# A change to a kernel

A Trainium2 kernel in raw Bass. Each change is traced through the code before it is run; then its result is given, and at the end why.

## The inputs

The reference program's inputs, by name, type and shape:

~~~text
x: float32 [128, 128, 256]
ctx_1024: float32 [128, 128, 256]
mask_1x1xSxS2_ik1: int32 [1, 1, 128, 128]
L0_attn_Wq: float32 [256, 256]
L0_attn_bq: float32 [256]
L0_attn_Wk: float32 [256, 256]
L0_attn_bk: float32 [256]
L0_attn_Wv: float32 [256, 256]
L0_attn_bv: float32 [256]
L0_attn_Wo: float32 [256, 256]
L0_attn_bo: float32 [256]
L0_xattn_wq_w: float32 [256, 256]
L0_xattn_wq_b: float32 [256]
L0_xattn_wk_w: float32 [256, 256]
L0_xattn_wk_b: float32 [256]
L0_xattn_wv_w: float32 [256, 256]
L0_xattn_wv_b: float32 [256]
L0_xattn_wo_w: float32 [256, 256]
L0_xattn_wo_b: float32 [256]
L0_ffn_W_fc: float32 [1024, 256]
L0_ffn_ln_w: float32 [1024]
L0_ffn_ln_b: float32 [1024]
L0_ffn_W_proj: float32 [256, 1024]
~~~

## The kernel

This version passes the check below. Parts that the changes do not touch are left out, as marked.

~~~python
from contextlib import ExitStack
import concourse.bass as bass
from concourse import mybir
F32, F16, BF16, I32 = mybir.dt.float32, mybir.dt.float16, mybir.dt.bfloat16, mybir.dt.int32
ALU = mybir.AluOpType
ACT = mybir.ActivationFunctionType
AX = mybir.AxisListType
P = 128
B, S, D = 128, 128, 256
H = 16
HD = D // H
F = 1024
G = 4
NG = B // G
T = G * S
KT = D // P
FT = F // P
PAIRS = H // 2
HALF = 64
# ... lines 20 to 25 stand in the diff
LN_EPS = 1e-5
GAMMA_EPS = 1e-6
MASKED = 1e-9
NEG = -1e30
HI, LO = 0, 1
SPLITS = ((HI, HI), (LO, HI), (HI, LO))
# ... lines 32 to 41 left out
class Shared:
    def __init__(self, sb):
        self.WT = sb("WT", [P, 8, 2, KT, D], F16)
        self.wfcT = sb("wfcT", [P, KT, F], F16)
        self.wpT = sb("wpT", [P, FT, D], F16)
        self.bcol = sb("bcol", [P, 4, KT])
        self.boB = sb("boB", [P, 2, D])
        self.lnwc = sb("lnwc", [P, FT])
        self.s2B = sb("s2B", [P, D])
        self.c2B = sb("c2B", [P, D])
        self.ident = sb("ident", [P, P])
        self.ident16 = sb("ident16", [P, P], F16)
        self.pick = sb("pick", [P, 2, P], BF16)
        self.mhalf = sb("mhalf", [P, G])
        self.eps = sb("eps", [P, G])
# ... lines 57 to 63 stand in the diff
    ps = lambda name, shape, dt=F32: stack.enter_context(nc.psum_tensor(name, shape, dt))
    sem = lambda name: program.enter_context(nc.semaphore(name))
    return sb, ps, sem
def wait(engine, sem, count):
    if not isinstance(count, int) or count > 0:
        engine.wait_ge(sem, count)
def decoder_layer_kernel(nc, ins, out):
    x2_dram = nc.dram_tensor("x2_scratch", (B, S, D), F32, kind="Internal").ap()
    with ExitStack() as stack:
        sb, _, _ = allocators(nc, stack, stack)
        sh = Shared(sb)
        setup(nc, stack, ins, sh)
        attention(nc, stack, ins, sh, x2_dram)
        ffn(nc, stack, sh, x2_dram, out)
# ... lines 78 to 84 stand in the diff
        fnat = sb("fnat", [P, 2, F * KT])
        neg = sb("neg", [P, 2, F * KT])
        junk = sb("junk", [P, F * KT])
        wpT32 = sb("wpT32", [P, FT, D])
        lnb_col = sb("lnb_col", [P, FT])
        bv_col = sb("bv_col", [P, 2 * KT])
        bvB = sb("bvB", [P, 2, 2 * KT, P], F16)
        lnbB = sb("lnbB", [P, FT, P])
        lnwB = sb("lnwB", [P, FT, P])
        ones = sb("ones", [P, P])
# ... lines 95 to 100 stand in the diff
        ident2 = sb("ident2", [P, 2, 2, HALF])
        bank = ps("setup_bank", [P, 8, 512])
        w_in = sem("w_in")
# ... lines 104 to 110 left out
        m_done, mc_done, m_T, m_out, cnt_done = sem("m_done"), sem("mc_done"), sem("m_T"), sem("m_out"), sem("cnt_done")
        scaled, bv_split, bo_mm, bo_done = sem("scaled"), sem("bv_split"), sem("bo_mm"), sem("bo_done")
        NSMALL = 4 + 2 + 2 + 1 + 1
        with nc.Block() as block:
            @block.sync
            def _(sp):
                for n, w in enumerate(ins.weights):
                    sp.dma_start(wnat[:, n], w.rearrange("(m p) i -> p m i", p=P)).then_inc(w_in, 16)
                for n, b in enumerate(ins.qk_biases):
                    sp.dma_start(bcol[:, n], b.rearrange("(m p) -> p m", p=P), allow_slow_non_contiguous=True).then_inc(small_in, 16)
                for n, b in enumerate(ins.v_biases):
                    sp.dma_start(bv_col[:, n * KT:(n + 1) * KT], b.rearrange("(m p) -> p m", p=P), allow_slow_non_contiguous=True).then_inc(small_in, 16)
                sp.dma_start(lnb_col[:, :], ins.lnb.rearrange("(t p) -> p t", p=P), allow_slow_non_contiguous=True).then_inc(small_in, 16)
            @block.scalar
            def _(act):
# ... lines 126 to 130 left out
                act.dma_start(sh.lnwc[:, :], ins.lnw.rearrange("(t p) -> p t", p=P), allow_slow_non_contiguous=True).then_inc(small_in, 16)
# ... lines 132 to 136 left out
                for n in range(8):
                    act.wait_ge(w_T, n + 1)
                    nc.scalar.activation(WT[:, n, HI], bank[:, n, :].rearrange("p (k o) -> p k o", k=KT),
                                         ACT.Copy, scale=WS).then_inc(w_hi, 1)
            @block.gpsimd
            def _(pool):
# ... lines 143 to 147 left out
                nc.gpsimd.memset(sh.eps[:, :], LN_EPS).then_inc(zeroed, 1)
# ... lines 149 to 153 left out
            def _(dve):
                dve.wait_ge(total_done, 1)
                nc.vector.tensor_scalar(thr[:, :], bank[:, 7, 0:2], 1.0 / (F * D), GAMMA_EPS, ALU.mult, ALU.add).then_inc(gamma_done, 1)
                dve.wait_ge(gamma_done, 1)
                nc.vector.tensor_scalar(nthr[:, :], thr[:, :], -0.5, None, ALU.mult).then_inc(thr_done, 1)
                dve.wait_ge(thr_done, 1)
                nc.vector.tensor_scalar(thr[:, :], thr[:, :], 0.5, None, ALU.mult).then_inc(thr_done, 1)
# ... lines 161 to 163 left out
                for n in range(2):
                    dve.wait_ge(neg_done, n + 1)
                    nc.vector.scalar_tensor_tensor(fnat[:, n], fnat[:, n], thr[:, n:n + 1], neg[:, n],
                                                   ALU.is_gt, ALU.subtract).then_inc(tern_done, 1)
                for n in range(8):
                    dve.wait_ge(w_hi, n + 1)
                    nc.vector.scalar_tensor_tensor(WT[:, n, LO].rearrange("p k o -> p (k o)"), bank[:, n, :], WS,
                                                   WT[:, n, HI].rearrange("p k o -> p (k o)"),
                                                   ALU.mult, ALU.subtract).then_inc(w_lo, 1)
                dve.wait_ge(small_in, 16 * NSMALL)
                nc.vector.tensor_scalar(bcol[:, :, :], bcol[:, :, :], WS, None, ALU.mult).then_inc(scaled, 1)
# ... lines 175 to 185 left out
                for kt in range(KT):
                    dve.wait_ge(f_T, kt + 1)
                    nc.vector.tensor_copy(wfcT[:, kt].rearrange("p (a h) -> p a h", a=2), bank[:, 2 * kt:2 * kt + 2, :]).then_inc(f_out, 1)
# ... lines 189 to 192 left out
                nc.vector.tensor_copy(c2B[:, :], bank[:, 0, 0:D]).then_inc(c2_done, 1)
                nc.vector.tensor_copy(s2B[:, :], bank[:, 0, D:2 * D]).then_inc(c2_done, 1)
                dve.wait_ge(bo_mm, 1)
                nc.vector.scalar_tensor_tensor(boB[:, :, :].rearrange("p n d -> p (n d)"), bank[:, 2, :], 1.0 / WS,
                                               boB[:, :, :].rearrange("p n d -> p (n d)"), ALU.mult, ALU.add).then_inc(bo_done, 1)
# ... lines 198 to 202 left out
                nc.vector.tensor_reduce(cntW[:, :], maskc[:, :], AX.X, ALU.add).then_inc(cnt_done, 1)
                for n in range(2):
                    half = slice(HALF * n, HALF * (n + 1))
                    nc.vector.tensor_copy(maskc2[:, n], maskc[:, half].unsqueeze(1).broadcast_to([P, 2, HALF]))
                    nc.vector.tensor_copy(ident2[:, n], ident[:, half].unsqueeze(1).broadcast_to([P, 2, HALF])).then_inc(dup_done, 1)
                    for h in range(2):
                        nc.vector.tensor_copy(pick[half, h, HALF * h:HALF * (h + 1)], ident[half, half])
                dve.wait_ge(cnt_done, 1)
# ... lines 211 to 217 stand in the diff
                for n, to in enumerate((maskB4, maskBT4)):
                    for h in range(2):
                        at = (2 * n + h) * S
                        nc.vector.tensor_scalar(to[:, h], bank[:, 3, at:at + S].unsqueeze(1).broadcast_to([P, G, S]), NEG, None,
                                                ALU.mult).then_inc(m_out, 1)
            @block.tensor
            def _(pe):
# ... lines 225 to 264 left out
                nc.tensor.transpose(bank[:, 1, 0:S], maskc[:, :], ident[:, :]).then_inc(m_T, 1)
                pe.wait_ge(dup_done, 2)
                for n, (rows, cols) in enumerate(((ident2, maskc), (maskc2, ident))):
                    for h in range(2):
                        at = (2 * n + h) * S
                        last = nc.tensor.matmul(bank[:, 3, at:at + S], rows[:, h].rearrange("p a c -> p (a c)"), cols[:, :], start=True, stop=True)
                last.then_inc(mB_mm, 1)
class Chain:
    def __init__(self, name, sb, ps, sem, first_weight, prob):
        n = name
        self.cross = name == "cross"
        self.wq, self.wk, self.wv, self.wo = range(first_weight, first_weight + 4)
        self.which = 1 if self.cross else 0
        self.pb = 2 if self.cross else 0
        self.tb = 0 if self.cross else 2
        self.src = sb(n + "_src", [P, G, D])
# ... lines 281 to 284 left out
        self.xn = sb(n + "_xn", [P, G, D])
        self.xb = sb(n + "_xb", [P, G, D])
        self.xs = sb(n + "_xs", [P, 2, G, D], F16)
        self.xhl = sb(n + "_xhl", [P, 2, KT, T], F16)
        self.qk = sb(n + "_qk", [P, 4, KT, T], F16)
# ... lines 290 to 302 stand in the diff
            self.loaded = sem("self_loaded")
        self.stats_done = sem(n + "_stats_done")
        self.moments = sem(n + "_moments")
# ... lines 306 to 309 left out
        self.xs_hi = sem(n + "_xs_hi")
        self.xs_lo = sem(n + "_xs_lo")
# ... lines 312 to 317 left out
        self.v_ready = sem(n + "_v_ready")
        self.stacked = sem(n + "_stacked")
        self.s_mm = sem(n + "_s_mm")
        self.max_done = sem(n + "_max_done")
        self.negm_ready = sem(n + "_negm_ready")
        self.mT_ready = sem(n + "_mT_ready")
        self.mT_out = sem(n + "_mT_out")
        self.m_in = [sem(n + "_m_in_first"), sem(n + "_m_in_last")]
# ... lines 326 to 341 stand in the diff
def attention(nc, program, ins, sh, x2_dram):
    x_groups = ins.x.rearrange("(n b) s d -> n s b d", b=G)
    ctx_groups = ins.ctx.rearrange("(n b) s d -> n s b d", b=G)
    x2_groups = x2_dram.rearrange("(n b) s d -> n s b d", b=G)
    with ExitStack() as stack:
        sb, ps, sem = allocators(nc, stack, program)
        prob = sb("prob", [P, 2, 4, T])
        slf = Chain("self", sb, ps, sem, 0, prob)
        crs = Chain("cross", sb, ps, sem, 4, prob)
# ... lines 351 to 365 stand in the diff
        def step(slot, i):
            slot(crs, slf, present(i - 1), present(i), present(i + 1), present(i))
            slot(slf, crs, present(i + 1), present(i - 1), present(i), present(i + 2))
# ... lines 369 to 375 left out
        def out_bank(ch, qd):
            return ch.bk[:, 2, :] if qd == QUADS - 1 else (slf if ch.cross else crs).bk[:, 2 + qd % 2, :]
        def turned_bank(ch, qd):
            return ch.bk[:, 1, :] if qd == QUADS - 1 else (slf if ch.cross else crs).bk[:, (0, 1, 3)[qd], :]
        def stack_rows(sp, ch, g, block, heads):
            parts, done, count = ((slice(1, 3), ch.qk_hi, 4), (slice(0, 3, 2), ch.qk_lo, 2), (slice(1, 4, 2), ch.qk_lo, 4))[block]
            if not heads:
# ... lines 383 to 390 stand in the diff
                sp.wait_ge(cs_lo, proj + 1)
                sp.dma_start(cin[:, :, :], ctx_group).then_inc(c_loaded, 16)
            if proj is not None:
                stack_rows(sp, x, proj, 0, range(FT))
                stack_rows(sp, x, proj, 1, range(FT))
                stack_rows(sp, x, proj, 2, range(FT))
                if not x.cross and present(proj + 1) is not None:
                    x_group = x_groups[proj + 1]
                    sp.wait_ge(slf.xb_ready, proj + 1)
                    sp.dma_start(slf.src[:, :, :], x_group).then_inc(slf.loaded, 16)
            if x.cross and tail is not None:
# ... lines 402 to 424 stand in the diff
                    wait(pool, crs.xb_ready, tail)
                pool.wait_ge(x.op_out, tail + 1)
                y_out = crs.att if x.cross else crs.src
                nc.gpsimd.tensor_tensor(y_out[:, :, :], x.att[:, :, :], x.xb[:, :, :], ALU.add).then_inc(x.y_ready, 1)
            if proj is not None:
                pool.wait_ge(x.xn_ready, proj + 1)
                wait(pool, x.y_ready, proj)
                nc.gpsimd.tensor_tensor(x.xb[:, :, :], x.src[:, :, :], sh.boB[:, x.which:x.which + 1, :].broadcast_to([P, G, D]),
                                        ALU.add).then_inc(x.xb_ready, 1)
# ... lines 434 to 443 stand in the diff
            act.wait_ge(ch.qk_mm, 4 * g + n + 1)
            if n == 0:
                wait(act, ch.stacked, 16 * STACK_DMAS * g)
            act.activation(ch.qk[:, 1 + n // 2, n % 2], qk_bank(ch, n), ACT.Identity,
                           bias=sh.bcol[:, 2 * ch.which + n // 2, n % 2:n % 2 + 1]).then_inc(ch.qk_hi, 1)
        def act_slot(y, x, att, tail, proj, norm):
            act = nc.scalar
            def both(turned, hl, bank, ready, g):
                if g is not None:
                    act.wait_ge(turned, g + 1)
                    act.activation(hl[:, :].rearrange("p a k t -> p a (k t)"), x.bk[:, bank:bank + 2, :].bitcast(F16),
                                   ACT.Copy).then_inc(ready, 1)
            def split_context():
                if norm is not None:
                    act.wait_ge(c_loaded, 16 * norm + 16)
                    act.activation(cs[:, HI], cin[:, :, :], ACT.Copy).then_inc(cs_hi, 1)
            def split_norm():
# ... lines 461 to 470 stand in the diff
                        act_qk(act, x, proj, n)
            def values_out():
                if proj is not None:
                    for n in range(2):
                        act.wait_ge(x.v_mm, 2 * proj + n + 1)
                        act.activation(x.vals[:, 2 * n:2 * n + 2, :, 0:HD].rearrange("p b h d -> p (b h) d"),
                                       x.bk[:, x.pb + n, :].rearrange("p (a d) -> p a d", d=HD), ACT.Copy).then_inc(x.v_ready, 1)
            def products_out():
                if tail is not None:
                    act.wait_ge(x.op_mm, tail + 1)
                    act.activation(x.att[:, :, :].rearrange("p b d -> p (b d)"), x.bk[:, x.tb:x.tb + 2, :].rearrange("p a d -> p (a d)"),
# ... lines 482 to 501 stand in the diff
                act.activation(y.negmT[:, :], y.bk[0:H, 0, 0:T // 2].bitcast(F16), ACT.Copy).then_inc(y.mT_out, 1)
                act.wait_ge(y.mT_out, att + 1)
                for kt in range(KT):
                    for r in range(2):
                        act.dma_start(y.stk[HALF * r + STACK:HALF * (r + 1), 0, :, kt],
                                      y.negmT[:, :].unsqueeze(1).broadcast_to([H, FT // 2, T])).then_inc(y.m_in[kt], 16)
            if x.cross:
# ... lines 509 to 514 left out
            if att is not None:
                for p in range(PAIRS):
                    qd, two = p // 2, 2 * (p % 2)
                    if p == 2 and x.cross:
                        products_out()
                    if p == 4 and y.cross:
                        split_context()
                    if p == (6 if y.cross else 4):
                        split_norm()
                    if p % 2 == 0 and qd > 1:
# ... lines 525 to 538 stand in the diff
                                     sh.bcol[:, 2 * ch.which + n // 2, n % 2:n % 2 + 1],
                                     ch.qk[:, 1 + n // 2, n % 2], ALU.add, ALU.subtract).then_inc(ch.qk_lo, 1)
        def dve_max(dve, ch, g, m):
            dve.wait_ge(ch.s_mm, 8 * g + m + 1)
# ... lines 543 to 551 stand in the diff
                else:
                    wait(dve, ch.y_ready, g)
            if ch.cross:
# ... lines 555 to 569 stand in the diff
                if att is not None:
                    for m in eights:
                        dve_max(dve, y, att, m)
            def tiles(*some):
# ... lines 574 to 582 stand in the diff
                maxima(4)
                tiles(1)
                maxima(5, 6, 7)
            else:
                maxima(4)
                tiles(0)
                maxima(5)
                tiles(1)
                maxima(6, 7)
            if att is not None:
# ... lines 593 to 611 stand in the diff
                    dve.wait_ge(slf.y_ready, norm + 1)
                else:
                    dve.wait_ge(slf.loaded, 16 * norm + 16)
                for b in range(G):
                    dve.bn_stats(y.stats[:, b], y.src[:, b]).then_inc(y.stats_done, 1)
                dve.wait_ge(y.stats_done, 4 * norm + 4)
# ... lines 618 to 621 left out
                dve.wait_ge(y.moments, norm + 1)
                dve.tensor_scalar(y.ve[:, :], y.mv[:, :, 1], LN_EPS, None, ALU.add).then_inc(y.var_ready, 1)
            if norm is not None:
                dve.wait_ge(y.rstd_ready, norm + 1)
                for b in range(G):
                    last = dve.tensor_scalar(y.xn[:, b], y.src[:, b], y.mv[:, b, 0:1], y.rstd[:, b:b + 1],
# ... lines 628 to 639 stand in the diff
                    last = nc.tensor.matmul(ch.bk[:, bank, :], sh.WT[:, w, wp, kt, tile * P:(tile + 1) * P], moving[:, a, kt, :],
                                            start=(n == 0 and kt == 0), stop=(n == 2 and kt == KT - 1))
            return last
        def token_product(ch, bank, w, b, tokens):
            for n, (a, wp) in enumerate(SPLITS):
                for kt in range(KT):
                    last = nc.tensor.matmul(ch.bk[:, bank, (b % 2) * D:(b % 2 + 1) * D], tokens[:, a, kt, b * S:(b + 1) * S],
                                            sh.WT[:, w, wp, kt, :], start=(n == 0 and kt == 0), stop=(n == 2 and kt == KT - 1))
            return last
        def turn_split(ch, bank, split):
            for part in (HI, LO):
                out = ch.bk[:, bank + part, :].bitcast(F16)
                for kt in range(KT):
                    for b in range(G):
                        at = kt * T + b * S
                        last = nc.tensor.transpose(out[:, at:at + S], split[:, part, b, kt * P:(kt + 1) * P], sh.ident16[:, :])
            return last
        def add_mask(pe, ch, bank, mask):
            for h in range(2):
                for r in range(2):
                    rows = slice(HALF * r, HALF * (r + 1))
                    pe.matmul(ch.bk[:, bank + r, :], sh.pick[rows, h], mask[rows, h],
                              start=(h == 0), stop=False, skip_group_check=True)
        def pe_scores(pe, ch, g, m):
            b, eight = divmod(m, 2)
            if m == 0:
                pe.wait_ge(ch.stacked, 16 * STACK_DMAS * (g + 1))
                pe.wait_ge(ch.v_ready, 2 * g + 2)
                wait(pe, ch.op_out, g)
# ... lines 669 to 672 left out
            for j in range(4):
                for r in range(2):
                    rows = slice(HALF * r, HALF * r + STACK)
# ... lines 676 to 678 left out
        def pe_shifted(pe, ch, g, p):
# ... lines 680 to 682 left out
            if p == 1 and ch.cross:
# ... lines 684 to 686 left out
            if ch.cross:
                add_mask(pe, ch, bank, sh.maskBT4)
            for b in range(G):
                for r in range(2):
                    rows = slice(HALF * r, HALF * (r + 1))
                    last = pe.matmul(ch.bk[:, bank + r, b * S:(b + 1) * S], ch.stk[rows, 1, p % 4, p // 4, b * S:(b + 1) * S],
                                     ch.stk[rows, 0, p % 4, p // 4, b * S:(b + 1) * S], start=not ch.cross, stop=True, skip_group_check=True)
            last.then_inc(ch.st_mm, 1)
# ... lines 695 to 711 stand in the diff
            def scores(*eights):
                if att is not None:
                    for m in eights:
                        if m == 1 and tail is not None:
                            pe.wait_ge(x.ao_ready, 4 * tail + 3)
                        pe_scores(pe, y, att, m)
            def tiles(*some):
                if proj is not None:
                    for n in some:
                        if n > 1:
                            pe.wait_ge(x.qk_lo, 4 * proj + n - 1)
                        tile_product(x, x.pb + n % 2, (x.wq, x.wk)[n // 2], n % 2, other if n > 1 else x.xhl).then_inc(x.qk_mm, 1)
# ... lines 724 to 728 left out
                        last = token_product(x, x.pb + b // 2, x.wv, b, other)
                        if b % 2:
                            last.then_inc(x.v_mm, 1)
# ... lines 732 to 738 stand in the diff
                            last.then_inc(x.op_mm, 1)
# ... lines 740 to 758 stand in the diff
                scores(1)
                scores(2)
                if proj is not None:
                    pe.wait_ge(cs_lo, proj + 1)
                    if tail is not None:
                        pe.wait_ge(x.ao_ready, 4 * tail + 4)
                    turn_split(x, x.tb, cs).then_inc(cT_ready, 1)
# ... lines 766 to 768 left out
                tiles(0)
                scores(4)
                tiles(1)
# ... lines 772 to 778 stand in the diff
                scores(7)
                products(0, 1)
                turn_maxima()
# ... lines 782 to 785 left out
            else:
                scores(1, 2)
                if proj is not None:
                    if tail is not None:
# ... lines 790 to 796 stand in the diff
                scores(5)
                tiles(1)
                scores(6)
                tiles(2)
                scores(7)
                tiles(3)
                products(0, 1)
                turn_maxima()
# ... lines 805 to 815 stand in the diff
                        pe_shifted(pe, y, att, p)
                        if p == 1 and x.cross:
                            products(3)
                    if qd == 1:
                        if proj is not None:
                            pe.wait_ge(x.qk_lo, 4 * proj + 4)
                            pe.wait_ge(x.v_ready, 2 * proj + 2)
                    if qd == (2 if x.cross else 1) and tail is not None:
# ... lines 824 to 833 stand in the diff
            def _(sp):
                sp.dma_start(slf.src[:, :, :], x_groups[0]).then_inc(slf.loaded, 16)
                sp.dma_start(cin[:, :, :], ctx_groups[0]).then_inc(c_loaded, 16)
                sp.wait_ge(primed, 8)
                steps(sp, lambda *a: sp_slot(sp, *a))
                sp.wait_ge(stored, 16 * NG)
            @block.gpsimd
            def _(pool):
                for ch in (slf, crs):
                    nc.gpsimd.memset(ch.vals[:, :, :, :], 0.0).then_inc(primed, 1)
                    nc.gpsimd.memset(ch.stk[:, 1], 0.0).then_inc(primed, 1)
# ... lines 845 to 850 left out
                for ch in (slf, crs):
                    nc.gpsimd.memset(ch.vals[:, :, :, HD:HD + 1], WS).then_inc(primed, 1)
# ... lines 853 to 863 left out
def ffn(nc, program, sh, x2_dram, out):
# ... lines 865 to 869 left out
    with ExitStack() as stack:
        sb, ps, sem = allocators(nc, stack, program)
        src = sb("ffn_src", [P, 2, G, D])
# ... lines 873 to 877 left out
        xn = sb("ffn_xn", [P, G, D])
# ... lines 879 to 913 left out
        def sp_body(sp, i):
            for half in range(2):
                k = 2 * i + half
                if here(k - 2):
                    out_group = out_groups[k - 2]
                    sp.wait_ge(y_ready, 4 * (k - 1))
                    sp.dma_start(out_group, y[:, half]).then_inc(stored[half], 16)
                if here(k + 1) and here(k + 3):
                    x2_group = x2_groups[k + 3]
                    sp.wait_ge(xc_ready, k + 2)
                    sp.dma_start(src[:, 1 - half], x2_group).then_inc(loaded[1 - half], 16)
        def pool_body(i):
            pool = nc.gpsimd
            for half in range(2):
                k = 2 * i + half
                n, q = k + 1, k - 1
                if here(n):
                    pool.wait_ge(moments, n + 1)
                    pool.tensor_tensor(ve[:, :], mv[:, :, 1], sh.eps[:, :], ALU.add).then_inc(var_ready, 1)
                    pool.wait_ge(var_ready, n + 1)
                    wait(pool, xn_ready, 2 * n)
                    pool.tensor_tensor(rstd[:, :], ve[:, :], sh.mhalf[:, :], ALU.pow).then_inc(rstd_ready, 1)
                if here(q):
                    pool.wait_ge(hmv_ready, 4 * (q + 1))
                    pool.tensor_tensor(hve[:, :], hmv[:, 1 - half, :, 1], sh.eps[:, :], ALU.add).then_inc(hve_ready, 1)
                    pool.wait_ge(hve_ready, q + 1)
                    wait(pool, y_ready, 4 * (q - 1))
                    pool.tensor_tensor(hrstd[:, 1 - half], hve[:, :], sh.mhalf[:, :], ALU.pow).then_inc(hrstd_ready, 1)
                    pool.wait_ge(shift_ready, q + 1)
                    pool.wait_ge(xc_ready, q + 1)
                    pool.tensor_tensor(y[:, 1 - half], y[:, 1 - half], xc[:, 1 - half], ALU.add).then_inc(base_ready, 1)
                if here(n):
                    pool.wait_ge(xn_ready, 2 * (n + 1))
                    wait(pool, base_ready, n - 1)
                    pool.tensor_tensor(xc[:, 1 - half], src[:, 1 - half], sh.c2B[:, :].unsqueeze(1).broadcast_to([P, G, D]),
                                       ALU.add).then_inc(xc_ready, 1)
        def act_body(i):
            act = nc.scalar
            for half in range(2):
                k = 2 * i + half
                n, q = k + 1, k - 1
                for s in range(STEPS):
                    if here(q):
                        act.wait_ge(gT_ready, 8 * q + s + 1)
                        wait(act, y_mm, 8 * (q - 1) + s + 1)
                        act.activation(ghl[:, HI, s], tbk[:, TURN_BANK[s]], ACT.Copy, scale=sh.lnwc[:, s:s + 1]).then_inc(ghi_ready, 1)
                    if here(k):
                        act.wait_ge(h_mm, 8 * k + s + 1)
                        if s == 0:
                            wait(act, gT_ready, 8 * (k - 1))
                            wait(act, hmv_ready, 4 * (k - 1))
                        act.activation(hid[:, half, s // 2, s % 2 * HF:(s % 2 + 1) * HF], hbk[:, s % 2], ACT.Gelu).then_inc(hid_ready, 1)
                    if s in (2, 3) and here(n):
                        if s == 2:
                            act.wait_ge(nmr_ready, n + 1)
                            wait(act, xT_ready, 2 * n)
# ... lines 970 to 972 left out
                    if s in (4, 6) and here(n):
                        pair = s // 2 - 2
                        act.wait_ge(xT_ready, 2 * n + pair + 1)
                        if pair == 0:
                            wait(act, h_mm, 8 * (n - 1))
# ... lines 978 to 984 left out
        def dve_body(i):
# ... lines 986 to 993 left out
            for half in range(2):
                k = 2 * i + half
                n, q, f = k + 1, k - 1, k - 2
                for s in range(STEPS):
# ... lines 998 to 1027 left out
                    if s in (4, 6) and here(n):
                        pair = s // 2 - 2
                        dve.wait_ge(xhi_ready, 2 * n + pair + 1)
                        at = slice(2 * S * pair, 2 * S * (pair + 1))
# ... lines 1032 to 1036 left out
        def pe_body(i):
            pe = nc.tensor
            def second(q, t):
                pe.wait_ge(glo_ready, 8 * q + t + 1)
                for b in range(G):
                    if t == 0 and b % 2 == 0:
                        wait(pe, y_ready, 4 * (q - 1) + b + 2)
                    for part in (HI, LO):
                        last = pe.matmul(ybk[:, b], ghl[:, part, t, b * S:(b + 1) * S], sh.wpT[:, t],
                                         start=(t == 0 and part == HI and b % 2 == 0), stop=(t == FT - 1 and part == LO),
                                         skip_group_check=True)
# ... lines 1048 to 1120 left out
~~~

## The check

Each version is built for the chip and then run in the instruction-level simulator with its race detector on. The run must end, and the outputs must be finite and agree with the reference within bounds. A version can fail by a data race, a semaphore race, a deadlock, NaN or inf, wrong values, a read of memory that it has not written, or a refusal by the build. The simulator fills memory that was never written with NaN and refuses most reads of bytes that still belong to an earlier tile.

## Change 1, to the kernel above

~~~diff
--- before.py
+++ after.py
@@ -20,6 +20,7 @@
 STACK = 3 * HD
 QUADS = H // 4
 VW = 32
+BLOCKS = S // VW
 WS = 8.0
 SHIFT = WS * WS
 EXP_SCALE = 1.0 / (HD ** 0.5 * SHIFT)
@@ -57,7 +58,7 @@
         self.maskB4 = sb("maskB4", [P, 2, 4, S], BF16)
         self.maskBT4 = sb("maskBT4", [P, 2, G, S], BF16)
         self.maskcT = sb("maskcT", [P, S])
-        self.cntW = sb("cntW", [P, 1])
+        self.cntL = sb("cntL", [P, BLOCKS])
         self.mfloor = sb("mfloor", [P, 1])
 def allocators(nc, stack, program):
     sb = lambda name, shape, dt=F32: stack.enter_context(nc.sbuf_tensor(name, shape, dt))
@@ -78,7 +79,7 @@
 def setup(nc, program, ins, sh):
     WT, wfcT, wpT, bcol, boB, c2B, s2B = sh.WT, sh.wfcT, sh.wpT, sh.bcol, sh.boB, sh.c2B, sh.s2B
     ident, ident16, pick, mhalf = sh.ident, sh.ident16, sh.pick, sh.mhalf
-    maskB4, maskBT4, maskcT, cntW, mfloor = sh.maskB4, sh.maskBT4, sh.maskcT, sh.cntW, sh.mfloor
+    maskB4, maskBT4, maskcT, cntL, mfloor = sh.maskB4, sh.maskBT4, sh.maskcT, sh.cntL, sh.mfloor
     with ExitStack() as stack:
         sb, ps, sem = allocators(nc, stack, program)
         wnat = sb("wnat", [P, 8, KT, D])
@@ -95,6 +96,7 @@
         asum = sb("asum", [P, 2])
         thr = sb("thr", [P, 2])
         nthr = sb("nthr", [P, 2])
+        cntW = sb("cntW", [P, 1])
         imask = sb("imask", [P, S], I32)
         maskc = sb("maskc", [P, S])
         maskc2 = sb("maskc2", [P, 2, 2, HALF])
@@ -211,7 +213,10 @@
                 nc.vector.tensor_scalar(mfloor[:, :], cntW[:, :], 0.0, NEG, ALU.is_le, ALU.mult).then_inc(cnt_done, 1)
                 dve.wait_ge(cnt_done, 2)
                 nc.vector.tensor_scalar(mfloor[:, :], mfloor[:, :], MASKED * HD ** 0.5 * SHIFT, None, ALU.add).then_inc(cnt_done, 1)
-                nc.vector.tensor_scalar(cntW[:, :], cntW[:, :], WS, None, ALU.mult).then_inc(cnt_done, 1)
+                for jq in range(4):
+                    for block in range(BLOCKS):
+                        nc.vector.tensor_scalar(cntL[VW * jq:VW * (jq + 1), block:block + 1], cntW[VW * block:VW * (block + 1), :], WS, None,
+                                                ALU.mult).then_inc(cnt_done, 1)
                 dve.wait_ge(m_T, 1)
                 nc.vector.tensor_copy(maskcT[:, :], bank[:, 1, 0:S]).then_inc(m_out, 1)
                 dve.wait_ge(mB_mm, 1)
@@ -290,13 +295,12 @@
         self.stk = sb(n + "_stk", [P, 2, FT // 2, KT, T], F16)
         self.vals = sb(n + "_vals", [P, G, H, VW])
         self.prob = prob
-        self.oT = self.qk[:, :, :, :].rearrange("p a k t -> p (a k t)").bitcast(F32).rearrange("p (q t) -> p q t", q=QUADS)
         self.mx = sb(n + "_mx", [P, G * H])
         self.negm = sb(n + "_negm", [P, G * H], F16)
         self.negmT = sb(n + "_negmT", [H, T], F16)
         self.rec = sb(n + "_rec", [P, QUADS, G * 4])
         self.att = sb(n + "_att", [P, G, D])
-        self.asp = sb(n + "_asp", [P, 2, G, D], F16)
+        self.attT = sb(n + "_attT", [P, KT, T])
         self.ahl = sb(n + "_ahl", [P, 2, KT, T], F16)
         self.bk = ps(n + "_bk", [P, 4, 512])
         if not self.cross:
@@ -326,16 +330,14 @@
         self.st_mm = sem(n + "_st_mm")
         self.exp_done = sem(n + "_exp_done")
         self.pv_done = sem(n + "_pv_done")
-        self.o_out = sem(n + "_o_out")
-        self.oT_ready = sem(n + "_oT_ready")
+        self.o_turned = sem(n + "_o_turned")
         if self.cross:
             self.den_ready = sem("cross_den_ready")
         self.rec_ready = sem(n + "_rec_ready")
         self.ao_ready = sem(n + "_ao_ready")
-        self.as_hi = sem(n + "_as_hi")
-        self.as_lo = sem(n + "_as_lo")
         self.aT_ready = sem(n + "_aT_ready")
-        self.ahl_ready = sem(n + "_ahl_ready")
+        self.a_hi = sem(n + "_a_hi")
+        self.a_lo = sem(n + "_a_lo")
         self.op_mm = sem(n + "_op_mm")
         self.op_out = sem(n + "_op_out")
         self.y_ready = sem(n + "_y_ready")
@@ -351,15 +353,14 @@
         cin = sb("ctx_in", [P, G, D])
         cs = sb("ctx_s", [P, 2, G, D], F16)
         chl = sb("ctx_hl", [P, 2, KT, T], F16)
-        earg = sb("earg", [P, G * H])
-        ew = sb("ew", [P, G, H])
-        ue = sb("ue", [P, G, H, HD + 1])
-        total = sb("total", [P, QUADS, G, 4, HD + 1])
+        earg = sb("earg", [P, BLOCKS * G * QUADS])
+        ew = sb("ew", [P, BLOCKS, G, QUADS])
+        ue = sb("ue", [P, BLOCKS, G, QUADS, HD + 1])
         held = sb("held_wait", [P, 1])
         primed = sem("primed")
         c_loaded, cs_hi, cs_lo = sem("c_loaded"), sem("cs_hi"), sem("cs_lo")
         cT_ready, chl_ready = sem("cT_ready"), sem("chl_ready")
-        earg_ready, ew_ready, ecnt_ready = sem("earg_ready"), sem("ew_ready"), sem("ecnt_ready")
+        m_turned, earg_ready, ew_ready, ecnt_ready = sem("m_turned"), sem("earg_ready"), sem("ew_ready"), sem("ecnt_ready")
         u_mm, ue_ready, stored = sem("u_mm"), sem("ue_ready"), sem("stored")
         def present(g):
             return g if not isinstance(g, int) or 0 <= g < NG else None
@@ -383,8 +384,8 @@
                 return
             sp.wait_ge(done, 4 * g + count)
             for j in heads:
-                rows, to = slice(HD * j, HD * j + HD), HALF * (j % 2) + HD * block
-                sp.dma_start(ch.stk[to:to + HD, :, j // 2], ch.qk[rows, parts]).then_inc(ch.stacked, 16)
+                rows, to = slice(HD * j, HD * j + HD), HALF * (j // 2 % 2) + HD * block
+                sp.dma_start(ch.stk[to:to + HD, :, 2 * (j % 2) + j // 4], ch.qk[rows, parts]).then_inc(ch.stacked, 16)
         def sp_slot(sp, y, x, att, tail, proj, norm):
             if x.cross and proj is not None and present(proj + 1) is not None:
                 ctx_group = ctx_groups[proj + 1]
@@ -402,23 +403,21 @@
                 x2_group = x2_groups[tail]
                 sp.wait_ge(crs.y_ready, tail + 1)
                 sp.dma_start(x2_group, crs.att[:, :, :]).then_inc(stored, 16)
-        FIRST, LAST = slice(0, D - 4 * HD), slice(D - 4 * HD, D)
         def pool_slot(pool, y, x, att, tail, proj, norm):
             def deviations():
                 if norm is not None:
                     pool.wait_ge(y.var_ready, norm + 1)
                     wait(pool, y.xn_ready, norm)
                     nc.gpsimd.tensor_tensor(y.rstd[:, :], y.ve[:, :], sh.mhalf[:, :], ALU.pow).then_inc(y.rstd_ready, 1)
-            def lo(src, split, hi_ready, lo_ready, count, cols=slice(0, D)):
+            def lo(src, split, hi_ready, lo_ready, count):
                 pool.wait_ge(hi_ready, count)
-                nc.gpsimd.tensor_tensor(split[:, LO, :, cols], src[:, :, cols], split[:, HI, :, cols],
-                                        ALU.subtract).then_inc(lo_ready, 1)
+                nc.gpsimd.tensor_tensor(split[:, LO], src, split[:, HI], ALU.subtract).then_inc(lo_ready, 1)
             if tail is not None:
-                lo(x.att, x.asp, x.as_hi, x.as_lo, 2 * tail + 2, LAST)
+                lo(x.attT[:, 1], x.ahl[:, :, 1], x.a_hi, x.a_lo, 2 * tail + 2)
             if x.cross:
                 deviations()
                 if norm is not None:
-                    lo(y.xn, y.xs, y.xs_hi, y.xs_lo, norm + 1)
+                    lo(y.xn[:, :, :], y.xs, y.xs_hi, y.xs_lo, norm + 1)
             if tail is not None:
                 pool.wait_ge(x.xb_ready, tail + 1)
                 if not x.cross:
@@ -434,10 +433,10 @@
             if not x.cross:
                 deviations()
                 if norm is not None:
-                    lo(cin, cs, cs_hi, cs_lo, norm + 1)
-                    lo(y.xn, y.xs, y.xs_hi, y.xs_lo, norm + 1)
+                    lo(cin[:, :, :], cs, cs_hi, cs_lo, norm + 1)
+                    lo(y.xn[:, :, :], y.xs, y.xs_hi, y.xs_lo, norm + 1)
             if att is not None:
-                lo(y.att, y.asp, y.as_hi, y.as_lo, 2 * att + 1, FIRST)
+                lo(y.attT[:, 0], y.ahl[:, :, 0], y.a_hi, y.a_lo, 2 * att + 1)
         def qk_bank(ch, n):
             return ch.bk[:, ch.pb + n % 2, :]
         def act_qk(act, ch, g, n):
@@ -461,10 +460,10 @@
                 if norm is not None:
                     act.wait_ge(y.xn_ready, norm + 1)
                     act.activation(y.xs[:, HI], y.xn[:, :, :], ACT.Copy).then_inc(y.xs_hi, 1)
-            def split_outputs(ch, g, quads, cols):
+            def split_outputs(ch, g, kt):
                 if g is not None:
-                    act.wait_ge(ch.ao_ready, 4 * g + quads)
-                    act.activation(ch.asp[:, HI, :, cols], ch.att[:, :, cols], ACT.Copy).then_inc(ch.as_hi, 1)
+                    act.wait_ge(ch.aT_ready, 2 * g + kt + 1)
+                    act.activation(ch.ahl[:, HI, kt], ch.attT[:, kt], ACT.Copy).then_inc(ch.a_hi, 1)
             def tiles(*some):
                 if proj is not None:
                     for n in some:
@@ -482,20 +481,17 @@
                                    ACT.Copy, scale=1.0 / WS).then_inc(x.op_out, 1)
             if x.cross:
                 both(x.xT_ready, x.xhl, x.pb, x.xhl_ready, proj)
-                split_outputs(x, tail, 4, LAST)
+                split_outputs(x, tail, 1)
                 both(cT_ready, chl, x.tb, chl_ready, proj)
-                tiles(0, 1)
-                both(x.aT_ready, x.ahl, x.tb, x.ahl_ready, tail)
-                tiles(2, 3)
+                tiles(0, 1, 2, 3)
             else:
-                split_outputs(x, tail, 4, LAST)
+                split_outputs(x, tail, 1)
                 both(x.xT_ready, x.xhl, x.pb, x.xhl_ready, proj)
-                both(x.aT_ready, x.ahl, x.tb, x.ahl_ready, tail)
                 tiles(0, 1, 2, 3)
             if att is not None:
                 if y.cross:
                     act.wait_ge(earg_ready, att + 1)
-                    act.activation(ew[:, :, :].rearrange("p b h -> p (b h)"), earg[:, :], ACT.Exp, scale=HD ** -0.5).then_inc(ew_ready, 1)
+                    act.activation(ew[:, :, :, :].rearrange("p t b q -> p (t b q)"), earg[:, :], ACT.Exp, scale=HD ** -0.5).then_inc(ew_ready, 1)
                 act.wait_ge(y.mT_ready, att + 1)
                 for kt in range(KT):
                     wait(act, y.m_in[kt], 32 * att)
@@ -525,14 +521,11 @@
                         act.wait_ge(y.pv_done, 4 * att + qd - 1)
                     act.wait_ge(y.st_mm, 8 * att + p + 1)
                     act.activation(y.prob[:, qd % 2, two:two + 2], y.bk[:, two:two + 2, :], ACT.Exp, scale=EXP_SCALE).then_inc(y.exp_done, 1)
-                act.wait_ge(y.pv_done, 4 * att + QUADS)
-                act.wait_ge(y.o_out, 4 * att + QUADS - 1)
-                act.activation(y.oT[:, QUADS - 1], out_bank(y, QUADS - 1), ACT.Copy).then_inc(y.o_out, 1)
             else:
                 if y.cross:
                     split_context()
                 split_norm()
-            split_outputs(y, att, 3, FIRST)
+            split_outputs(y, att, 0)
         def dve_qk(dve, ch, g, n):
             dve.wait_ge(ch.qk_hi, 4 * g + n + 1)
             dve.scalar_tensor_tensor(ch.qk[:, 3 * (n // 2), n % 2], qk_bank(ch, n),
@@ -543,9 +536,12 @@
             o = 2 * (m % 2)
             dve.tensor_reduce(ch.mx[:, 8 * m:8 * m + 8].rearrange("p (j r) -> p r j", r=2),
                               ch.bk[:, o:o + 2, :].rearrange("p r (j k) -> p r j k", j=4), AX.X, ALU.max).then_inc(ch.max_done, 1)
+        def dve_turn_outputs(dve, ch, g, qd):
+            dve.wait_ge(ch.pv_done, 4 * g + qd + 1)
+            dve.transpose(turned_bank(ch, qd), out_bank(ch, qd)).then_inc(ch.o_turned, 1)
         def dve_normalise(dve, ch, g, qd):
-            dve.wait_ge(ch.oT_ready, 4 * g + qd + 1)
-            o = turned_bank(ch, qd).rearrange("p (b h c) -> p b h c", b=G, h=4)[:, :, :, 0:HD + 1]
+            dve.wait_ge(ch.o_turned, 4 * g + qd + 1)
+            o = turned_bank(ch, qd).rearrange("p (b t c) -> p b t c", b=G, t=BLOCKS)[:, :, :, 0:HD + 1]
             if qd == 0:
                 if ch.cross:
                     wait(dve, stored, 16 * g)
@@ -555,15 +551,20 @@
                 if qd == 0:
                     dve.wait_ge(ue_ready, 2 * g + 2)
                     dve.wait_ge(ecnt_ready, g + 1)
-                dve.tensor_tensor(total[:, qd], o, ue[:, :, 4 * qd:4 * qd + 4, :], ALU.add).then_inc(ch.den_ready, 1)
+                dve.tensor_tensor(o, o, ue[:, :, :, qd, :].rearrange("p t b c -> p b t c"), ALU.add).then_inc(ch.den_ready, 1)
                 dve.wait_ge(ch.den_ready, 4 * g + qd + 1)
-                o = total[:, qd]
             num, den = o[:, :, :, 0:HD], o[:, :, :, HD]
-            dve.reciprocal(ch.rec[:, qd].rearrange("p (b h) -> p b h", b=G), den).then_inc(ch.rec_ready, 1)
+            rec = ch.rec[:, qd].rearrange("p (b t) -> p b t", b=G)
+            dve.reciprocal(rec, den).then_inc(ch.rec_ready, 1)
             dve.wait_ge(ch.rec_ready, 4 * g + qd + 1)
-            dve.tensor_tensor(ch.att[:, :, qd * 4 * HD:(qd + 1) * 4 * HD].rearrange("p b (h d) -> p b h d", d=HD), num,
-                              ch.rec[:, qd].rearrange("p (b h) -> p b h", b=G).unsqueeze(3).broadcast_to([P, G, 4, HD]),
+            kt, side = divmod(qd, 2)
+            att = ch.att[:, :, :].rearrange("p b d -> p (b d)")[:, kt * T:(kt + 1) * T].rearrange("p (b t c) -> p b t c", b=G, t=BLOCKS)
+            dve.tensor_tensor(att[:, :, :, HD * side:HD * (side + 1)], num, rec.unsqueeze(3).broadcast_to([P, G, BLOCKS, HD]),
                               ALU.mult).then_inc(ch.ao_ready, 1)
+        def dve_turn_att(dve, ch, g, kt):
+            dve.wait_ge(ch.ao_ready, 4 * g + 2 * kt + 2)
+            wait(dve, ch.a_lo, 2 * (g - 1) + kt + 1)
+            dve.transpose(ch.attT[:, kt], ch.att[:, :, :].rearrange("p b d -> p (b d)")[:, kt * T:(kt + 1) * T]).then_inc(ch.aT_ready, 1)
         def dve_slot(y, x, att, tail, proj, norm):
             dve = nc.vector
             def maxima(*eights):
@@ -574,9 +575,12 @@
                 if proj is not None:
                     for n in some:
                         dve_qk(dve, x, proj, n)
+            if tail is not None:
+                dve_turn_outputs(dve, x, tail, QUADS - 1)
             maxima(0)
             if tail is not None:
                 dve_normalise(dve, x, tail, QUADS - 1)
+                dve_turn_att(dve, x, tail, 1)
             maxima(1, 2, 3)
             if x.cross:
                 tiles(0)
@@ -593,19 +597,20 @@
                 dve.wait_ge(y.max_done, 8 * att + 8)
                 if y.cross:
                     dve.tensor_scalar(y.negm[:, :], y.mx[:, :], sh.mfloor[:, :], -1.0 / SHIFT, ALU.max, ALU.mult).then_inc(y.negm_ready, 1)
-                    dve.wait_ge(y.negm_ready, att + 1)
-                    dve.tensor_scalar(earg[:, :], y.negm[:, :], 0.0, MASKED * HD ** 0.5, ALU.min, ALU.add).then_inc(earg_ready, 1)
+                    dve.wait_ge(m_turned, att + 1)
+                    dve.tensor_scalar(earg[:, :], y.bk[:, 1, 0:BLOCKS * G * QUADS], 0.0, MASKED * HD ** 0.5, ALU.min, ALU.add).then_inc(earg_ready, 1)
                 else:
                     dve.tensor_scalar(y.negm[:, :], y.mx[:, :], -1.0 / SHIFT, None, ALU.mult).then_inc(y.negm_ready, 1)
             tiles(2, 3)
             if att is not None and y.cross:
                 dve.wait_ge(ew_ready, att + 1)
-                dve.tensor_scalar(ue[:, :, :, HD], ew[:, :, :], sh.cntW[:, :], None, ALU.mult).then_inc(ecnt_ready, 1)
+                dve.tensor_tensor(ue[:, :, :, :, HD].rearrange("p t b q -> p t (b q)"), ew[:, :, :, :].rearrange("p t b q -> p t (b q)"),
+                                  sh.cntL[:, :].unsqueeze(2).broadcast_to([P, BLOCKS, G * QUADS]), ALU.mult).then_inc(ecnt_ready, 1)
                 for n in range(2):
                     dve.wait_ge(u_mm, 2 * att + n + 1)
-                    dve.tensor_tensor(ue[:, 2 * n:2 * n + 2, :, 0:HD].rearrange("p b h d -> p (b h) d"),
+                    dve.tensor_tensor(ue[:, 2 * n:2 * n + 2, :, :, 0:HD].rearrange("p t b q d -> p (t b q) d"),
                                       y.bk[:, 2 + n, :].rearrange("p (a d) -> p a d", d=HD),
-                                      ew[:, 2 * n:2 * n + 2].rearrange("p b h -> p (b h)").unsqueeze(2).broadcast_to([P, 2 * H, HD]),
+                                      ew[:, 2 * n:2 * n + 2].rearrange("p t b q -> p (t b q)").unsqueeze(2).broadcast_to([P, 2 * H, HD]),
                                       ALU.mult).then_inc(ue_ready, 1)
             if norm is not None:
                 if y.cross:
@@ -628,12 +633,15 @@
                                              ALU.subtract, ALU.mult)
                 last.then_inc(y.xn_ready, 1)
             if att is not None:
+                if proj is not None:
+                    dve.wait_ge(x.v_ready, 2 * proj + 2)
+                if tail is not None:
+                    dve.wait_ge(x.op_out, tail + 1)
                 for qd in range(QUADS - 1):
-                    dve.wait_ge(y.pv_done, 4 * att + qd + 1)
-                    dve.tensor_copy(y.oT[:, qd], out_bank(y, qd)).then_inc(y.o_out, 1)
-                    if qd:
-                        dve_normalise(dve, y, att, qd - 1)
-                dve_normalise(dve, y, att, QUADS - 2)
+                    dve_turn_outputs(dve, y, att, qd)
+                    dve_normalise(dve, y, att, qd)
+                    if qd == 1:
+                        dve_turn_att(dve, y, att, 0)
         def tile_product(ch, bank, w, tile, moving):
             for n, (a, wp) in enumerate(SPLITS):
                 for kt in range(KT):
@@ -695,17 +703,12 @@
         def pe_values(pe, ch, g, qd):
             pe.wait_ge(ch.exp_done, 8 * g + 2 * qd + 2)
             if qd == 2:
-                pe.wait_ge(ch.o_out, 4 * g + 1)
+                pe.wait_ge(ch.o_turned, 4 * g + 1)
             for b in range(G):
                 for jq in range(4):
-                    last = pe.matmul(out_bank(ch, qd)[32 * jq:32 * jq + VW, b * S:(b + 1) * S], ch.vals[:, b, 4 * qd + jq, :],
+                    last = pe.matmul(out_bank(ch, qd)[VW * jq:VW * (jq + 1), b * S:(b + 1) * S], ch.vals[:, b, 8 * (qd // 2) + 2 * jq + qd % 2, :],
                                      ch.prob[:, qd % 2, jq, b * S:(b + 1) * S], start=True, stop=True, skip_group_check=True)
             last.then_inc(ch.pv_done, 1)
-        def pe_turn_outputs(pe, ch, g, qd):
-            pe.wait_ge(ch.o_out, 4 * g + qd + 1)
-            for b in range(G):
-                last = pe.transpose(turned_bank(ch, qd)[:, b * S:(b + 1) * S], ch.oT[:, qd, b * S:(b + 1) * S], sh.ident[:, :])
-            last.then_inc(ch.oT_ready, 1)
         def pe_slot(y, x, att, tail, proj, norm):
             pe = nc.tensor
             other = chl if x.cross else x.xhl
@@ -732,7 +735,7 @@
             def products(*batches):
                 if tail is not None:
                     if 0 in batches:
-                        pe.wait_ge(x.ahl_ready, tail + 1)
+                        pe.wait_ge(x.a_lo, 2 * tail + 2)
                     for b in batches:
                         last = token_product(x, x.tb + b // 2, x.wo, b, x.ahl)
                         if b == G - 1:
@@ -740,19 +743,20 @@
             def turn_input():
                 pe.wait_ge(x.xs_lo, proj + 1)
                 turn_split(x, x.pb, x.xs).then_inc(x.xT_ready, 1)
-            def turn_att():
-                if tail is not None:
-                    pe.wait_ge(x.as_lo, 2 * tail + 2)
-                    turn_split(x, x.tb, x.asp).then_inc(x.aT_ready, 1)
             def turn_maxima():
                 if att is not None:
                     pe.wait_ge(y.negm_ready, att + 1)
                     for b in range(G):
                         last = pe.transpose(y.bk[0:H, 0, b * S // 2:(b + 1) * S // 2].bitcast(F16), y.negm[:, b * H:(b + 1) * H], sh.ident16[:, :])
                     last.then_inc(y.mT_ready, 1)
+                    if y.cross:
+                        for jq in range(4):
+                            for block in range(BLOCKS):
+                                at = block * G * QUADS
+                                last = pe.matmul(y.bk[VW * jq:VW * (jq + 1), 1, at:at + G * QUADS], sh.ident16[:, VW * block:VW * (block + 1)],
+                                                 y.negm[:, :].rearrange("p (a j) -> p j a", j=4)[:, jq], start=True, stop=True, skip_group_check=True)
+                        last.then_inc(m_turned, 1)
             scores(0)
-            if tail is not None:
-                pe_turn_outputs(pe, x, tail, QUADS - 1)
             if x.cross:
                 if proj is not None:
                     turn_input()
@@ -772,7 +776,6 @@
                 scores(5)
                 if proj is not None:
                     pe.wait_ge(chl_ready, proj + 1)
-                turn_att()
                 tiles(2)
                 scores(6)
                 tiles(3)
@@ -790,7 +793,6 @@
                         pe.wait_ge(x.ao_ready, 4 * tail + 4)
                     turn_input()
                 scores(3, 4)
-                turn_att()
                 if proj is not None:
                     pe.wait_ge(x.xhl_ready, proj + 1)
                 tiles(0)
@@ -805,11 +807,15 @@
                 products(2, 3)
                 values()
             if att is not None and y.cross:
-                for b in range(G):
-                    last = pe.matmul(y.bk[:, 2 + b // 2, (b % 2) * D:(b % 2 + 1) * D], sh.maskcT[:, :],
-                                     y.vals[:, b, :, 0:HD], start=True, stop=True)
-                    if b % 2:
+                for block in range(BLOCKS):
+                    for jq in range(4):
+                        heads = y.vals[:, :, :, 0:HD].rearrange("p b (k j s) d -> p j (b k) s d", k=KT, s=2)[:, jq]
+                        at = (block % 2) * D
+                        last = pe.matmul(y.bk[VW * jq:VW * (jq + 1), 2 + block // 2, at:at + D], sh.maskcT[:, VW * block:VW * (block + 1)],
+                                         heads, start=True, stop=True, skip_group_check=True)
+                    if block % 2:
                         last.then_inc(u_mm, 1)
+                pe.wait_ge(earg_ready, att + 1)
             if att is not None:
                 for qd in range(QUADS):
                     for p in range(2 * qd, 2 * qd + 2):
@@ -824,10 +830,7 @@
                         pe.wait_ge(x.op_out, tail + 1)
                     if qd > 0:
                         pe_values(pe, y, att, qd - 1)
-                    if qd > 1:
-                        pe_turn_outputs(pe, y, att, qd - 2)
                 pe_values(pe, y, att, QUADS - 1)
-                pe_turn_outputs(pe, y, att, QUADS - 2)
                 pe.wait_ge(y.ao_ready, 4 * att + 2)
         with nc.Block() as block:
             @block.sync
~~~

### Trace

1. Hunks in order.
- Constants and `Shared`: `BLOCKS = 4`; `cntW` becomes `cntL` [P,4], with `cntW` moved to setup.
- Setup DVE: 16 small `tensor_scalar` instructions write `cntL`, each incrementing `cnt_done`.
- `Chain`: `oT` and `asp` go, `attT` comes; `o_out`/`oT_ready` become `o_turned`; `as_hi/as_lo/ahl_ready` become `a_hi/a_lo`.
- `attention`: `earg`, `ew`, `ue` are reshaped by block, `total` goes, `m_turned` comes.
- `stack_rows`: new head placement in `stk`.
- Pool: `lo` works on `attT`/`ahl`. ACT: `split_outputs` per `kt`; the `both(aT...)` calls and the last output copy go.
- DVE: `dve_turn_outputs` and `dve_turn_att` come; normalise, `earg` and `ue` change layout.
- PE: `pe_turn_outputs` and `turn_att` go; `turn_maxima` gains 16 matmuls into `y.bk` bank 1; the u products are split by block; new wait on `earg_ready`.

2. Space. `asp` was 2·4·256·2 = 4096 bytes, `attT` is 2·512·4 = 4096. `total`, 4352 bytes, goes. No growth of note.

3. `cntL`. Does `cntW` exist before it is read? `dve.wait_ge(cnt_done, 1)` follows the `tensor_reduce` that writes `cntW`. Element (32jq+r, block) gets `cntW[32·block+r]`·8. The printed waits on `cnt_done` ask for 1 and 2, both met before the 16 new increments. Each new instruction has a single tensor input, so the two-input quadrant hang cannot arise from one of them.

4. Head order. For j in 0..7, `stk` row half is j//2%2 and slot 2(j%2)+j//4. `pe_shifted` with p, r reads slot p%4. For p=3, r=1: slot 3, so j%2=1, j//4=1, j//2%2=1, j=7. There qd=1 and jq=2·1+1=3; `pe_values` uses head 8·0+2·3+1 = 7. For p=4, r=0: kt=1, slot 0, j=0, head 8; qd=2, jq=0 gives 8+0+0 = 8. They agree.

5. Output layout. The Trainium skill's VectorE page says a DVE transpose turns independent 32×32 blocks. `out_bank` (32jq+c, b·128+32t+r) becomes (32jq+r, b·128+32t+c). Normalising writes c=16·side+d, and the second transpose gives feature 32jq+16side+d within tile kt, with qd=2kt+side. That is head 8kt+2jq+side, the natural feature order for `wo`. Are all 32 columns of `att` written before `dve_turn_att(kt)`? It waits `ao_ready` 4g+2kt+2, after both sides. This closes.

6. Maxima and masked term. `mx` columns run 8·eight+2j+r, that is 4qd+jq within a batch. `"p (a j) -> p j a"` at jq gives 16 columns (b, qd). The matmul writes `y.bk[32jq.., 1, 16·block..]`, and `earg` reads 64 columns. u uses heads 8k+2j+s in order (b,k,s) = (b,qd), N=8·2·16=256, half a bank. `ue` is (t,b,q,d), matching the `rearrange` in normalise. Is bank 1 of `y` free? `negm_ready` follows `max_done` 8, so scores m=6 are read. Does `pe_shifted` p=0 overwrite it before `earg` reads? `pe.wait_ge(earg_ready, att + 1)` closes that.

7. Deadlock at `m_turned`. DVE waits for it before `tiles(2, 3)`. PE reaches `turn_maxima` after `tiles(3)`, which asks for `qk_lo` 4·proj+2, given by DVE's earlier tiles 0 and 1. `products(0, 1)` asks for `a_lo` 2·tail+2: DVE's early `dve_turn_att(x, tail, 1)`, then ACT `split_outputs(x, tail, 1)`, then Pool's first `lo`. No cycle shows.

8. Within one chain's output loop. qd=0 is turned from other.bk[2] into other.bk[0], qd=1 from bk[3] into bk[1], qd=2 from bk[2] into bk[3]. `pe_values` qd=2 rewrites bk[2] after `o_turned` 4g+1. DVE waits `v_ready` and `op_out` before it writes turned banks in x's memory. The qd=2 write into bk[3] follows the wait on `o_turned` 4g+2. These close.

9. The last quad. `out_bank(ch, 3)` is `ch.bk[:, 2, :]`. It is read in the next slot by `dve_turn_outputs(dve, x, tail, QUADS - 1)`, which waits `pv_done` 4g+4. What keeps PE from rewriting `ch.bk[2]` until that read ends? For self, `pb`=0, `tb`=2: bank 2 is rewritten by `products`, behind `a_lo` 2·tail+2, which descends from this read. Bank 1 is rewritten by `turn_input`, behind `x.ao_ready` 4·tail+4. Closed for self.

10. For cross, `pb`=2, `tb`=0. Take step i=1. Slot A is y=crs, att=0, norm=1; slot B is y=slf, x=crs, tail=0, proj=1. PE ends slot A with `pe_values(pe, y, att, QUADS - 1)` into `crs.bk[2]`, then `pe.wait_ge(y.ao_ready, 4 * att + 2)`. In slot B it runs `scores(0)`, then for `x.cross` at once `turn_input()`, whose only wait is `pe.wait_ge(x.xs_lo, proj + 1)`, that is crs `xs_lo` ≥ 2. `turn_split(x, x.pb, x.xs)` writes banks 2 and 3 of `crs.bk`.

11. Does `xs_lo` ≥ 2 imply DVE has turned crs quad 3? Pool raises it in slot A from `lo(y.xn[:, :, :], y.xs, y.xs_hi, y.xs_lo, norm + 1)`. ACT raised `xs_hi` in `split_norm`, called at p==6 of slot A, before the exponentials that `pe_values` quad 3 needs. It can stand at 2 before bank 2 even receives quad 3. It says nothing about the DVE read.

12. Does another wait cover it? `ao_ready` 4·att+2 covers quads 0 and 1 only. `scores(0)` waits slf `stacked`, `v_ready` and `op_out`, all from slot A work. Lines 669 to 672 are left out; they are unchanged, so cannot name `o_turned`. No old semaphore raised after the DVE read can gate `scores(0)` either: next in DVE program order is `maxima(0)`, which needs `scores(0)`, and normalise follows that. The next `ao_ready` wait, 4·tail+3 before m=1, comes after `turn_input` and names an earlier quad.

13. The removed block was the guard: `pe_turn_outputs(pe, x, tail, QUADS - 1)` waited `o_out` 4g+4, after ACT had copied bank 2 out. PE's program order puts quad 3's write before the new write, but does not order DVE's read of the bank with that new write. So `dve.transpose(turned_bank(ch, 3), out_bank(ch, 3))`, reading `crs.bk[2]`, and the PE transposes into `crs.bk[2]` are unordered. The PSUM page states that a TensorE write and a VectorE read on one bank and quadrant at once are a collision; both span all four quadrants. It recurs in each slot B with both `tail` and `proj` present.

14. Remaining places. `cT` into crs banks 0 and 1 waits `ao_ready` 4·tail+4, so turned bank 1 is safe. `products` into crs bank 0 follows `chl_ready` when `proj` is present. `attT` reuse has the `a_lo` wait.

15. Weighing. Arithmetic, shapes and the new `m_turned` handshake hold. The missing order on `crs.bk[2]` rests on printed lines and is met on the first step with both a cross tail and a cross projection. The forecast is a data race on that PSUM bank, reported before values would matter.

Verdict before the run: it fails with a data race (chance of passing: 6 in 100).

### Result

The version failed with a data race.

~~~text
PsumBankConflict: PSUM bank conflict (core 0): DVE READ(cross_bk) and the earlier PE WRITE(cross_bk) both use PSUM bank 6, partitions 0-31, and nothing orders them: the earlier instruction is PE instruction #1118 and engine DVE is only synchronized with PE instructions through #1102.
Prior Instruction I-3631 :  PE Matmult out=[dt.float16@cross_bk_set+2944:[[4096, 128], [1, 128]]] in=[dt.float16@ident16_set:[[128, 128], [1, 128]], dt.float16@cross_xs_set+896:[[2048, 128], [1, 128]]] start_tensor_calc=True stop_tensor_calc=True is_transpose=True tile_size=(128, 128) tile_position=(0, 0) 
Current Instruction I-1810 : DVE StreamTranspose wait:S[cross_pv_done]>=4 out=[dt.float32@cross_bk_set+512:[[2048, 128], [1, 512]]] in=[dt.float32@cross_bk_set+1024:[[2048, 128], [1, 512]]]  update:S[cross_o_turned]++1
~~~

## Trying a fix

Steps 10 to 13 of the trace found this fault. The DVE StreamTranspose waiting on `cross_pv_done` is quad 3's turn out of bank 2, where `cross_bk_set+1024` starts; PE instruction #1118 is I-3631, the last float16 `turn_input` transpose of `cross_xs`, into PSUM bank 6, while DVE is synchronized only through #1102.

~~~diff
--- before.py
+++ after.py
@@ -760,4 +760,6 @@
             if x.cross:
                 if proj is not None:
+                    if tail is not None:
+                        pe.wait_ge(x.o_turned, 4 * tail + 4)
                     turn_input()
                 scores(1)
~~~

The fourth `o_turned` increment of a group comes after the read of bank 2, so `turn_input` can no longer overtake it. DVE issues that turn at the head of its slot and needs only `pv_done` 4·tail+4, which PE raised in the slot before; the wait closes no cycle. No memory is added. The self branch already waits for `ao_ready` 4·tail+4. A second hidden fault in later steps is the remaining risk, and looks small. Chance of passing: 88 in 100.

The patched version passed the check.

The run confirms that the wait orders PE behind DVE's quad 3 read and that no other fault shows; the patched version was not run on a chip. The patch cures the fault and keeps the whole change. It also holds the LO transposes into bank 3, which that read does not touch. I-3631, which the paragraph before the patch calls "the last float16 `turn_input` transpose", is the last HI one only: eight LO transposes follow.

## Why change 1 failed

Two engines that touch one PSUM bank and quadrant need an order between them; the message and the Trainium skill's PSUM page give this rule. Before the change `pe_turn_outputs(pe, x, tail, QUADS - 1)` kept it, through its wait on `o_out`. A chip could compute wrong values, depending on timing: that page describes wrong reads when the two accesses overlap, and an earlier PE write would simply replace quad 3's sums.

The trace in hindsight. The forecast was right, and steps 10 to 13 decided it. Their slot arguments recount correctly: at i=1, slot A has `att` 0 and `norm` 1, slot B has `tail` 0 and `proj` 1, so `xs_lo` >= 2 on both sides.

Step 4's use of `jq`=2·1+1 and step 6's `mx` column order lean partly on left-out lines of `pe_shifted` and `pe_scores`, and step 12 infers what the left-out `pe_scores` lines cannot name. The pass of the patched version, which adds one guarded wait, settles in the simulator the doubts about head order, the `m_turned` handshake and the other banks.

To carry over. When a change moves the evacuation of a PSUM bank to another engine or deletes the PE instruction that waited for it, look for PE's next write to that bank and quadrant. Require that it wait for the new read, through the read's own increment or one that can only come after the read, as `a_lo` and `ao_ready` do for the self chain.
